# A change to a kernel

A Trainium2 kernel in raw Bass. Each change is traced through the code before it is run; then its result is given, and at the end why.

## The inputs

From the reference program:

~~~python
kernel_name = 'mk_adj_ffn_d1_adj_r2_506bd7'
_drawn_inputs = setup_inputs
def setup_inputs(seed: int=0):
    np.random.seed(seed)
    _w = jnp.asarray
    def _rec_inputs():
        import jax
        import jax.numpy as jnp
        _gk = jax.random.key(seed)
        x = -0.0002928 + 1 * jax.random.normal(jax.random.fold_in(_gk, 1), (128, 128, 128), jnp.float32)
        _a = jax.random.bernoulli(jax.random.fold_in(_gk, 2), 0.0625, (128, 128, 128))
        _a = jnp.logical_or(_a, jnp.swapaxes(_a, -1, -2))
        _a = jnp.logical_or(_a, jnp.eye(128, dtype=bool))
        adj = _a.astype(jnp.int32)
        return (x, adj)
    x, adj = _rec_inputs()
    def _L0_gnn_setup():
        import jax, jax.numpy as jnp
        import numpy as np
        key = jax.random.key(seed)
        k1, k2, k3, k4 = jax.random.split(key, 4)
        B, N, F, U = (8, 1024, 128, 128)
        x = jax.random.normal(k1, (B, N, F), dtype=jnp.float32)
        adj = jax.random.randint(k2, (B, N, N), 0, 2, dtype=jnp.int32)
        W_msg = jax.random.normal(k3, (F, U), dtype=jnp.float32) / np.sqrt(F)
        W_upd = jax.random.normal(k4, (F, U), dtype=jnp.float32) / np.sqrt(F)
        bias = jnp.zeros((U,), dtype=jnp.float32)
        return {'x': x, 'adj': adj, 'W_msg': W_msg, 'W_upd': W_upd, 'bias': bias}
    _L0_gnn_all = _L0_gnn_setup()
    _L0_gnn_in = {k: v for k, v in _L0_gnn_all.items() if k in ('W_msg', 'W_upd', 'bias')}
    del _L0_gnn_all
    def _L0_ffn_setup():
        import jax, jax.numpy as jnp
        import numpy as np
        B, T, D, H, E = (16, 2048, 128, 256, 8)
        key = jax.random.key(seed)
        ks = jax.random.split(key, 5)
        x = jax.random.normal(ks[0], (B, T, D), dtype=jnp.float32)
        gate_w = jax.random.normal(ks[1], (D, E), dtype=jnp.float32) * 0.02
        gate_b = jnp.zeros((E,), dtype=jnp.float32)
        W1 = jax.random.normal(ks[2], (E, D, H), dtype=jnp.float32) * 0.02
        b1 = jnp.zeros((E, H), dtype=jnp.float32)
        W2 = jax.random.normal(ks[3], (E, H, D), dtype=jnp.float32) * 0.02
        b2 = jnp.zeros((E, D), dtype=jnp.float32)
        return {'x': x, 'gate_w': gate_w, 'gate_b': gate_b, 'W1': W1, 'b1': b1, 'W2': W2, 'b2': b2}
    _L0_ffn_all = _L0_ffn_setup()
    _L0_ffn_in = {k: v for k, v in _L0_ffn_all.items() if k in ('gate_w', 'gate_b', 'W1', 'b1', 'W2', 'b2')}
    del _L0_ffn_all
    return {'x': x, 'adj': adj, 'L0_gnn_W_msg': _L0_gnn_in['W_msg'], 'L0_gnn_W_upd': _L0_gnn_in['W_upd'], 'L0_gnn_bias': _L0_gnn_in['bias'], 'L0_ffn_gate_w': _L0_ffn_in['gate_w'], 'L0_ffn_gate_b': _L0_ffn_in['gate_b'], 'L0_ffn_W1': _L0_ffn_in['W1'], 'L0_ffn_b1': _L0_ffn_in['b1'], 'L0_ffn_W2': _L0_ffn_in['W2'], 'L0_ffn_b2': _L0_ffn_in['b2']}
def setup_inputs(seed=0):
    import zlib
    import numpy as np
    out = dict(_drawn_inputs(seed))
    spreads = {'L0_gnn_bias': (0.0, 0.1),
     'L0_ffn_gate_b': (0.0, 0.593),
     'L0_ffn_b1': (0.0, 0.8),
     'L0_ffn_b2': (0.0, 0.44)}
    factors = {'L0_ffn_gate_w': 3.375, 'L0_ffn_W1': 7.88, 'L0_ffn_W2': 7.158}
    for name, (base, spread) in spreads.items():
        noise = np.random.default_rng([zlib.crc32(name.encode()), seed]).standard_normal(out[name].shape)
        drawn = base * np.exp(spread * noise) if base else spread * noise
        out[name] = jnp.asarray(drawn.astype(out[name].dtype))
    for name, factor in factors.items():
        out[name] = (out[name] * factor).astype(out[name].dtype)
    return out
~~~

## The kernel

This version passes the check below. Lines that stand in the diff are not repeated here, as marked.

~~~python
from contextlib import ExitStack
import concourse.bass as bass
from concourse import mybir
F32 = mybir.dt.float32
F32R = mybir.dt.float32r
ACT = mybir.ActivationFunctionType
ALU = mybir.AluOpType
AX = mybir.AxisListType
P = 128
GRAPHS = 128
G = 4
TOK = G * P
TILES = GRAPHS // G
E = 8
H = 256
HC = H // P
EPS = 1e-5
SLOTS = 4
LAG = 3
def wait(engine, sem, count):
    if not isinstance(count, int) or count > 0:
        engine.wait_ge(sem, count)
def inside(n):
    return not isinstance(n, int) or 0 <= n < TILES
def at_most(n, most):
    return min(n, most) if isinstance(n, int) else n
def every_tile(engine, tile):
    for i in range(-3, SLOTS):
        tile(i, i % SLOTS)
    with engine.Fori(SLOTS, TILES - 2 * SLOTS + 1, SLOTS) as first:
        for j in range(SLOTS):
            tile(first + j, j)
    for i in range(TILES - SLOTS, TILES + 1):
        tile(i, i % SLOTS)
def gnn_moe(nc, x, adj, w_msg, w_upd, gnn_bias, gate_w, gate_b, w1, b1, w2, b2, out, cw_dram):
    x_t = x.rearrange("(t g) n f -> t n g f", g=G)
    adj_t = adj.rearrange("(t g) i j -> t i g j", g=G)
    out_t = out.rearrange("(t g) n f -> t n g f", g=G)
    ctx = ExitStack()
    with ctx:
        def sb(name, shape, dt=F32):
            return ctx.enter_context(nc.sbuf_tensor(name, shape, dt))
        def pb(name, shape):
            return ctx.enter_context(nc.psum_tensor(name, shape, F32))
        def sem(name):
            return ctx.enter_context(nc.semaphore(name))
        w1_raw = sb("w1_raw", [P, E, H])
        w2_raw = sb("w2_raw", [P, E * HC, P])
        w1_hi = sb("w1_hi", [P, E, H], F32R)
        w1_lo = sb("w1_lo", [P, E, H], F32R)
        w2_hi = sb("w2_hi", [P, E * HC, P], F32R)
        w2_lo = sb("w2_lo", [P, E * HC, P], F32R)
        w_gnn = sb("w_gnn", [P, 2 * P])
        bias_rows = sb("bias_rows", [P, P])
        gate_raw = sb("gate_raw", [P, E])
        gate_hi = sb("gate_hi", [P, E], F32R)
        gate_lo = sb("gate_lo", [P, E], F32R)
        gate_b_rows = sb("gate_b_rows", [P, E])
        b1_cols = sb("b1_cols", [P, E * HC])
        b2_cols = sb("b2_cols", [P, E])
        ident = sb("ident", [P, P])
        euler = sb("euler", [P, G, E])
        neg_half = sb("neg_half", [P, G])
        rank = sb("rank", [P, G, E])
# ... lines 65 to 73 stand in the diff
        upd_bias = sb("upd_bias", [P, G, P])
        deg_max = sb("deg_max", [P, G])
        deg_pos = sb("deg_pos", [P, G])
        deg_inv = sb("deg_inv", [P, G])
        deg_scale = sb("deg_scale", [P, G])
# ... lines 79 to 85 stand in the diff
        xt_hi = sb("xt_hi", [P, SLOTS, TOK], F32R)
        xt_lo = sb("xt_lo", [P, SLOTS, TOK], F32R)
        mean_gap = sb("mean_gap", [P, G])
        mean_sum = sb("mean_sum", [P, G])
        sq_sum = sb("sq_sum", [P, G])
        gap_sq = sb("gap_sq", [P, G])
        sq_all = sb("sq_all", [P, G])
        logits = sb("logits", [P, G, E])
        top_logit = sb("top_logit", [P, G])
        below_top = sb("below_top", [P, G, E])
        powers = sb("powers", [P, G, E])
        total = sb("total", [P, G])
        inv_total = sb("inv_total", [P, G])
        keys = sb("keys", [P, 2, G, E])
        key = sb("key", [P, 2, G])
        chosen = sb("chosen", [P, 2, G, E])
        rest = sb("rest", [P, G, E])
        best_rest = sb("best_rest", [P, G])
        below_best = sb("below_best", [P, G, E])
        both = sb("both", [P, G, E])
        kept = sb("kept", [P, G, E])
        cw = sb("cw", [P, G, E])
        cw_t = sb("cw_t", [E, 2, TOK])
        cw_rows = sb("cw_rows", [P, 2, E, TOK])
        gel = sb("gel", [P, 2, HC, TOK])
        gel_hi = sb("gel_hi", [P, 4, HC, TOK], F32R)
        gel_lo = sb("gel_lo", [P, 4, HC, TOK], F32R)
        weighted = sb("weighted", [P, 4, TOK])
        acc = sb("acc", [P, 2, TOK])
        result = sb("result", [P, 2, G, P])
        ps_hid = pb("ps_hid", [P, HC, TOK])
        ps_y = pb("ps_y", [P, 2, TOK])
        ps_gnn = pb("ps_gnn", [P, G, 2 * P])
        ps_t = pb("ps_t", [P, G, P])
        ps_s = pb("ps_s", [P, TOK])
        xn1_ps = ps_gnn[:, 0:2].rearrange("p a (g t) -> p (a g) t", g=2)
        consts_in = sem("consts_in")
        w_in = sem("w_in")
        w_hi_ready = sem("w_hi_ready")
        w_ready = sem("w_ready")
        blank = sem("blank")
        consts_ready = sem("consts_ready")
        x_in = [sem(f"x_in{j}") for j in range(SLOTS)]
# ... lines 129 to 134 stand in the diff
        gnn_done = sem("gnn_done")
        msg_ready = sem("msg_ready")
        upd_ready = sem("upd_ready")
        agg_done = sem("agg_done")
        deg_step = sem("deg_step")
        pre_relu_ready = sem("pre_relu_ready")
        x2_ready = sem("x2_ready")
        stats2_step = sem("stats2_step")
        rstd2_ready = sem("rstd2_ready")
        xn2_ready = sem("xn2_ready")
        xn2_t_done = sem("xn2_t_done")
        xt_hi_ready = sem("xt_hi_ready")
        xt_ready = sem("xt_ready")
        gate_done = sem("gate_done")
        below_step = sem("below_step")
        choice_step = sem("choice_step")
        powers_ready = sem("powers_ready")
        route_step = sem("route_step")
        cw_t_done = sem("cw_t_done")
        cw_t_ready = sem("cw_t_ready")
        cw_stored = [sem(f"cw_stored{j}") for j in range(2)]
        cw_in = [sem(f"cw_in{j}") for j in range(2)]
        hid_done = sem("hid_done")
        gel_done = sem("gel_done")
        gel_hi_ready = sem("gel_hi_ready")
        gel_ready = sem("gel_ready")
        y_done = sem("y_done")
        y_used = sem("y_used")
        added = sem("added")
# ... lines 164 to 170 stand in the diff
        ROUTE = 4
        block = ctx.enter_context(nc.Block())
        @block.sync
        def _(sp):
            def load_x(n, j):
                wait(sp, x2_ready, n - SLOTS + 1)
                sp.dma_start(xs[:, j], x_t[n]).then_inc(x_in[j], 16)
            load_x(0, 0)
            sp.dma_start(w_gnn[:, 0:P], w_msg).then_inc(consts_in, 16)
            sp.dma_start(w_gnn[:, P:], w_upd).then_inc(consts_in, 16)
            sp.dma_start(bias_rows[:], gnn_bias.partition_broadcast(P)).then_inc(consts_in, 16)
            load_x(1, 1)
            sp.dma_start(gate_raw[:], gate_w).then_inc(consts_in, 16)
            sp.dma_start(gate_b_rows[:], gate_b.partition_broadcast(P)).then_inc(consts_in, 16)
            sp.dma_start(w1_raw[:], w1.rearrange("e d h -> d e h")).then_inc(w_in, 16)
            sp.dma_start(w2_raw[:], w2.rearrange("e (c h) d -> h (e c) d", c=HC)).then_inc(w_in, 16)
            with nc.allow_non_contiguous_dma(reason="12 KB of biases, once"):
                sp.dma_start(b1_cols[:], b1.rearrange("e (c h) -> h (e c)", c=HC)).then_inc(consts_in, 16)
                sp.dma_start(b2_cols[:], b2.rearrange("e d -> d e")).then_inc(consts_in, 16)
            load_x(2, 2)
            load_x(3, 3)
            def tile(i, j):
                if inside(i) and inside(i + SLOTS):
                    load_x(i + SLOTS, j)
                if inside(i - 1):
                    sp.wait_ge(result_ready, i)
                    sp.dma_start(out_t[i - 1], result[:, (j - 1) % 2]).then_inc(out_stored[(j - 1) % 2], 16)
                if inside(i + 1):
                    n, k = i + 1, (j + 1) % 2
                    sp.compute_val(n + 1)
                    sp.compute_val(E * (n - 1))
                    sp.wait_ge(cw_t_ready, n + 1)
                    sp.dma_start(cw_dram[n], cw_t[:, k]).then_inc(cw_stored[k], 16)
                    sp.wait_ge(cw_stored[k], 16 * (n // 2 + 1) if isinstance(n, int) else 8 * (n - k) + 16)
                    wait(sp, y_used, E * (n - 1))
                    sp.dma_start(cw_rows[:, k].rearrange("p e t -> p (e t)"),
                                 cw_dram[n].rearrange("e t -> (e t)").partition_broadcast(P))\
                      .then_inc(cw_in[k], 16)
            every_tile(sp, tile)
            for k in range(2):
                sp.wait_ge(out_stored[k], 16 * (TILES // 2))
        @block.gpsimd
        def _(pool):
            def load_adj(n, j):
                wait(pool, agg_done, n - SLOTS + 1)
                pool.dma_start(adjs[:, j], adj_t[n]).then_inc(adj_in[j], 16)
            for j in range(SLOTS):
                load_adj(j, j)
            nc.gpsimd.memset(neg_half[:], -0.5)
            nc.gpsimd.memset(ident[:], 0.0).then_inc(blank, 1)
            nc.gpsimd.memset(msg_rows[:, :, P:], 1.0)
            nc.gpsimd.memset(euler[:], 2.718281828459045)
            for e in range(E):
                nc.gpsimd.memset(rank[:, :, e:e + 1], float(E - e))
            pool.wait_ge(blank, 1)
            nc.gpsimd.affine_select(out=ident[:], in_=ident[:], compare_op=ALU.not_equal, fill=1.0, base=0,
                                    pattern=[[-1, P]], channel_multiplier=1).then_inc(consts_ready, 1)
            pool.wait_ge(consts_ready, 1)
            def inverse_deviation(n, stats_step, var, ready, rstd):
                pool.wait_ge(stats_step, STATS * (n + 1))
                nc.gpsimd.tensor_tensor(rstd[:], var[:], neg_half[:], ALU.pow).then_inc(ready, 1)
            def add(n, j, e):
                pool.wait_ge(y_used, E * n + e + 1)
                if e > 1:
                    pool.wait_ge(added, (E - 1) * n + e - 1)
# ... lines 236 to 243 stand in the diff
                        nc.gpsimd.tensor_tensor(powers[:], euler[:], below_top[:], ALU.pow).then_inc(powers_ready, 1)
                    if s == 4 and inside(i + 2):
                        inverse_deviation(i + 2, stats2_step, var2, rstd2_ready, rstd2)
                    if s == 6 and inside(i) and inside(i + SLOTS):
                        load_adj(i + SLOTS, j)
                    e = (s - LAG) % E
                    n, k = (i, j) if s >= LAG else (i - 1, j - 1)
                    if inside(n) and e > 0:
                        add(n, k, e)
            every_tile(pool, tile)
        @block.scalar
        def _(act):
            act.wait_ge(consts_in, 7 * 16)
            nc.scalar.activation(gate_hi[:], gate_raw[:], ACT.Copy).then_inc(w_hi_ready, 1)
            act.wait_ge(w_in, 2 * 16)
            nc.scalar.activation(w1_hi[:], w1_raw[:], ACT.Copy).then_inc(w_hi_ready, 1)
            nc.scalar.activation(w2_hi[:], w2_raw[:], ACT.Copy).then_inc(w_hi_ready, 1)
            def tile(i, j):
                for s in range(E):
                    if s == 0 and inside(i + 2):
                        n = i + 2
# ... lines 265 to 270 stand in the diff
                        wait(act, cw_stored[k], 16 * (n // 2) if isinstance(n, int) else 8 * (n - k))
                        nc.scalar.activation(cw_t[:, k], ps_s[0:E, :], ACT.Copy).then_inc(cw_t_ready, 1)
                    if s == 6 and inside(i + 2):
                        act.wait_ge(xn2_t_done, i + 3)
                        nc.scalar.activation(xt_hi[:, (j + 2) % SLOTS], ps_t[:].rearrange("p g t -> p (g t)"),
                                             ACT.Copy).then_inc(xt_hi_ready, 1)
                    if s == 7 and inside(i + 3):
                        n = i + 3
                        act.wait_ge(xn1_t_done, n + 1)
                        wait(act, gnn_done, n)
                        nc.scalar.activation(xn1_t[:], xn1_ps, ACT.Copy).then_inc(xn1_t_ready, 1)
                    if inside(i):
                        ex = E * i + s
                        wait(act, gel_ready, ex - 1)
                        for c in range(HC):
                            act.wait_ge(hid_done, HC * ex + c + 1)
                            nc.scalar.activation(gel[:, s % 2, c], ps_hid[:, c], ACT.Gelu,
                                                 bias=b1_cols[:, HC * s + c:HC * s + c + 1]).then_inc(gel_done, 1)
                        act.wait_ge(gel_done, HC * ex + HC)
                        wait(act, y_done, ex - 3)
                        nc.scalar.activation(gel_hi[:, s % 4], gel[:, s % 2], ACT.Copy).then_inc(gel_hi_ready, 1)
            every_tile(act, tile)
        @block.vector
        def _(dve):
            dve.wait_ge(w_hi_ready, 1)
            nc.vector.tensor_tensor(gate_lo[:], gate_raw[:], gate_hi[:].bitcast(F32), ALU.subtract).then_inc(w_ready, 1)
            def split_weights():
# ... lines 298 to 391 stand in the diff
            def weigh(n, j, e):
                if e == 0:
                    dve.wait_ge(cw_in[j % 2], 16 * (n // 2 + 1) if isinstance(n, int) else 8 * (n - j % 2) + 16)
                    wait(dve, result_t_done, n - 1)
                    to = acc[:, j % 2]
                else:
                    wait(dve, added, (E - 1) * n + e - (4 if e > 4 else 7 if e == 4 else 3))
                    to = weighted[:, e % 4]
# ... lines 400 to 457 stand in the diff
            dve.wait_ge(consts_ready, 1)
            every_tile(dve, tile)
        @block.tensor
        def _(pe):
            pe.wait_ge(consts_in, 7 * 16)
            pe.wait_ge(consts_ready, 1)
            def first_product(n, j, e):
                ex = E * n + e
                for c in range(HC):
                    wait(pe, gel_done, HC * (ex - 1) + c + 1)
                    cols = slice(c * P, c * P + P)
                    nc.tensor.matmul(ps_hid[:, c], w1_hi[:, e, cols], xt_hi[:, j], start=True, stop=False)
                    nc.tensor.matmul(ps_hid[:, c], w1_hi[:, e, cols], xt_lo[:, j], start=False, stop=False)
                    nc.tensor.matmul(ps_hid[:, c], w1_lo[:, e, cols], xt_hi[:, j], start=False, stop=True)\
                      .then_inc(hid_done, 1)
            def second_product(n, e):
                ex = E * n + e
                pe.wait_ge(gel_ready, ex + 1)
                wait(pe, y_used, ex - 1)
                for c in range(HC):
                    w = HC * e + c
                    nc.tensor.matmul(ps_y[:, e % 2], w2_hi[:, w], gel_hi[:, e % 4, c], start=c == 0, stop=False)
                    nc.tensor.matmul(ps_y[:, e % 2], w2_hi[:, w], gel_lo[:, e % 4, c], start=False, stop=False)
                    last = nc.tensor.matmul(ps_y[:, e % 2], w2_lo[:, w], gel_hi[:, e % 4, c],
                                            start=False, stop=c == HC - 1)
                last.then_inc(y_done, 1)
            def tile(i, j):
                j2 = (j + 2) % SLOTS
                if isinstance(i, int) and i == 0:
                    pe.wait_ge(w_ready, 3)
                for s in range(E):
                    if s == 0 and inside(i + 2):
                        n = i + 2
                        pe.wait_ge(xn1_t_ready, n + 1)
                        for g in range(G):
                            last = nc.tensor.matmul(ps_gnn[:, g], xn1_t[:, g], w_gnn[:], start=True, stop=True)
                        last.then_inc(gnn_done, 1)
                    if s == 0 and inside(i + 1):
                        n, k = i + 1, (j + 1) % SLOTS
                        pe.wait_ge(xt_ready, n + 1)
                        pe.wait_ge(w_ready, 1)
                        wait(pe, cw_t_ready, n)
                        for g in range(G):
                            at = slice(g * P, g * P + P)
                            to = ps_s[:, g * E:g * E + E]
                            nc.tensor.matmul(to, xt_hi[:, k, at], gate_hi[:], start=True, stop=False)
                            nc.tensor.matmul(to, xt_lo[:, k, at], gate_hi[:], start=False, stop=False)
                            last = nc.tensor.matmul(to, xt_hi[:, k, at], gate_lo[:], start=False, stop=True)
                        last.then_inc(gate_done, 1)
                    if s == 2 and inside(i + 2):
                        n = i + 2
                        pe.wait_ge(adj_in[j2], 16 * (n // SLOTS + 1) if isinstance(n, int) else 4 * (n - j2) + 16)
                        pe.wait_ge(upd_ready, n + 1)
                        for g in range(G):
                            last = nc.tensor.matmul(ps_gnn[:, g, 0:P + 1], adjs[:, j2, g], msg_rows[:, g],
                                                    start=True, stop=True)
                        last.then_inc(agg_done, 1)
                    if s == 4 and inside(i - 1):
                        n, k = i - 1, (j - 1) % 2
                        pe.wait_ge(added, (E - 1) * (n + 1))
                        pe.wait_ge(xt_ready, at_most(n + 3, TILES))
                        wait(pe, result_ready, n)
                        for g in range(G):
                            last = nc.tensor.transpose(ps_t[:, g], acc[:, k, g * P:g * P + P], ident[:])
                        last.then_inc(result_t_done, 1)
                    if s == 5 and inside(i + 1):
                        n = i + 1
                        pe.wait_ge(route_step, ROUTE * (n + 1))
                        for g in range(G):
                            last = nc.tensor.transpose(ps_s[0:E, g * P:g * P + P], cw[:, g], ident[:])
                        last.then_inc(cw_t_done, 1)
                    if s == 6 and inside(i + 2):
                        n = i + 2
                        pe.wait_ge(xn2_ready, n + 1)
                        wait(pe, result_ready, i)
                        for g in range(G):
                            last = nc.tensor.transpose(ps_t[:, g], xn2[:, g], ident[:])
# ... lines 535 to 541 stand in the diff
                        last.then_inc(xn1_t_done, 1)
                    if inside(i):
                        first_product(i, j, s)
                    e = (s - LAG) % E
                    n = i if s >= LAG else i - 1
                    if inside(n):
                        second_product(n, e)
            every_tile(pe, tile)
_INS = ["x", "adj", "L0_gnn_W_msg", "L0_gnn_W_upd", "L0_gnn_bias", "L0_ffn_gate_w", "L0_ffn_gate_b",
        "L0_ffn_W1", "L0_ffn_b1", "L0_ffn_W2", "L0_ffn_b2"]
def kernel(**inputs):
    import numpy as np
    import concourse.bacc as bacc
    from concourse.bass_utils import run_bass_kernel_spmd as run
    nc = bacc.Bacc("TRN2", target_bir_lowering=False, num_devices=1)
    arrays, args = {}, []
    for name in _INS:
        a = np.ascontiguousarray(inputs[name])
        arrays[f"in_{name}"] = a
        args.append(nc.dram_tensor(f"in_{name}", a.shape, mybir.dt.from_np(a.dtype), kind="ExternalInput").ap())
    out = nc.dram_tensor("out", (GRAPHS, P, P), F32, kind="ExternalOutput").ap()
    cw_dram = nc.dram_tensor("cw_dram", (TILES, E, TOK), F32, kind="Internal").ap()
    gnn_moe(nc, *args, out, cw_dram)
    return run(nc, [arrays], core_ids=[0]).results[0]["out"]
~~~

## The check

Each version is built for the chip and then run in the instruction-level simulator with its race detector on. The run must end, and the outputs must be finite and agree with the reference within bounds. A version can fail by a data race, a semaphore race, a deadlock, NaN or inf, wrong values, a read of memory that it has not written, or a refusal by the build. The simulator fills memory that was never written with NaN and refuses most reads of bytes that still belong to an earlier tile.

## Change 1, to the kernel above

~~~diff
--- before.py
+++ after.py
@@ -65,9 +65,10 @@
         xs = sb("xs", [P, SLOTS, G, P])
         adjs = sb("adjs", [P, SLOTS, G, P])
         stats1 = sb("stats1", [P, G, 6])
-        mean1 = sb("mean1", [P, G])
+        neg_mean1 = sb("neg_mean1", [P, G])
         var1 = sb("var1", [P, G])
         rstd1 = sb("rstd1", [P, G])
+        shift1 = sb("shift1", [P, G])
         xn1 = sb("xn1", [P, G, P])
         xn1_t = sb("xn1_t", [P, G, P])
         msg_rows = sb("msg_rows", [P, G, P + 1])
@@ -79,7 +80,7 @@
         pre_relu = sb("pre_relu", [P, G, P])
         x2 = sb("x2", [P, SLOTS, G, P])
         stats2 = sb("stats2", [P, G, 6])
-        mean2 = sb("mean2", [P, G])
+        neg_mean2 = sb("neg_mean2", [P, G])
         var2 = sb("var2", [P, G])
         rstd2 = sb("rstd2", [P, G])
         xn2 = sb("xn2", [P, G, P])
@@ -129,6 +130,7 @@
         adj_in = [sem(f"adj_in{j}") for j in range(SLOTS)]
         stats1_step = sem("stats1_step")
         rstd1_ready = sem("rstd1_ready")
+        shift1_ready = sem("shift1_ready")
         xn1_ready = sem("xn1_ready")
         xn1_t_done = sem("xn1_t_done")
         xn1_t_ready = sem("xn1_t_ready")
@@ -164,7 +166,7 @@
         result_t_done = sem("result_t_done")
         result_ready = sem("result_ready")
         out_stored = [sem(f"out_stored{j}") for j in range(2)]
-        STATS = 6
+        STATS = 8
         DEG = 4
         BELOW = 3
         CHOICE = 10
@@ -236,8 +238,10 @@
                 nc.gpsimd.tensor_tensor(acc[:, j % 2], acc[:, j % 2], weighted[:, e % 4], ALU.add).then_inc(added, 1)
             def tile(i, j):
                 for s in range(E):
-                    if s == 0 and inside(i + 3):
+                    if s == 1 and inside(i + 3):
                         inverse_deviation(i + 3, stats1_step, var1, rstd1_ready, rstd1)
+                        pool.wait_ge(rstd1_ready, i + 4)
+                        nc.gpsimd.tensor_tensor(shift1[:], neg_mean1[:], rstd1[:], ALU.mult).then_inc(shift1_ready, 1)
                     if s == 1 and inside(i + 1):
                         pool.wait_ge(below_step, BELOW * (i + 2))
                         wait(pool, route_step, ROUTE * (i + 1))
@@ -265,6 +269,13 @@
                         act.wait_ge(gnn_done, n + 1)
                         wait(act, agg_done, n)
                         nc.scalar.activation(msg_rows[:, :, 0:P], ps_gnn[:, :, 0:P], ACT.Copy).then_inc(msg_ready, 1)
+                    if 3 <= s < 3 + G and inside(i + 3):
+                        g, j3 = s - 3, (j + 3) % SLOTS
+                        if g == 0:
+                            act.wait_ge(shift1_ready, i + 4)
+                            wait(act, xn1_t_done, i + 3)
+                        nc.scalar.activation(xn1[:, g], xs[:, j3, g], ACT.Identity, bias=shift1[:, g:g + 1],
+                                             scale=rstd1[:, g:g + 1]).then_inc(xn1_ready, 1)
                     if s == 5 and inside(i + 1):
                         n, k = i + 1, (j + 1) % 2
                         act.wait_ge(cw_t_done, n + 1)
@@ -298,94 +309,105 @@
                 dve.wait_ge(w_hi_ready, 3)
                 nc.vector.tensor_tensor(w1_lo[:], w1_raw[:], w1_hi[:].bitcast(F32), ALU.subtract).then_inc(w_ready, 1)
                 nc.vector.tensor_tensor(w2_lo[:], w2_raw[:], w2_hi[:].bitcast(F32), ALU.subtract).then_inc(w_ready, 1)
-            def statistics(n, rows, step, stats, mean, var):
+            def row_statistics(rows, step, stats):
                 for g in range(G):
                     last = nc.vector.bn_stats(stats[:, g], rows[:, g])
                 last.then_inc(step, 1)
-                half, mean_e, mean_o, sq_e, sq_o = P // 2, stats[:, :, 1], stats[:, :, 4], stats[:, :, 2], stats[:, :, 5]
+            def means(n, step, stats, neg_mean):
+                mean_e, mean_o, sq_e, sq_o = stats[:, :, 1], stats[:, :, 4], stats[:, :, 2], stats[:, :, 5]
                 dve.wait_ge(step, STATS * n + 1)
                 nc.vector.tensor_tensor(mean_gap[:], mean_e, mean_o, ALU.subtract).then_inc(step, 1)
                 nc.vector.tensor_tensor(mean_sum[:], mean_e, mean_o, ALU.add).then_inc(step, 1)
-                nc.vector.tensor_tensor(sq_sum[:], sq_e, sq_o, ALU.add)
+                nc.vector.tensor_tensor(sq_sum[:], sq_e, sq_o, ALU.add).then_inc(step, 1)
                 dve.wait_ge(step, STATS * n + 2)
-                nc.vector.scalar_tensor_tensor(gap_sq[:], mean_gap[:], half / 2.0, mean_gap[:], ALU.mult, ALU.mult)\
+                nc.vector.scalar_tensor_tensor(gap_sq[:], mean_gap[:], P / 4.0, mean_gap[:], ALU.mult, ALU.mult)\
                   .then_inc(step, 1)
                 dve.wait_ge(step, STATS * n + 3)
-                nc.vector.tensor_scalar(mean[:], mean_sum[:], 0.5, None, ALU.mult)
-                dve.wait_ge(step, STATS * n + 4)
+                nc.vector.tensor_scalar(neg_mean[:], mean_sum[:], -0.5, None, ALU.mult).then_inc(step, 1)
+            def squares(n, step):
+                dve.wait_ge(step, STATS * n + 5)
                 nc.vector.tensor_tensor(sq_all[:], sq_sum[:], gap_sq[:], ALU.add).then_inc(step, 1)
-                dve.wait_ge(step, STATS * n + 5)
+            def variances(n, step, var):
+                dve.wait_ge(step, STATS * n + 7)
                 nc.vector.tensor_scalar(var[:], sq_all[:], 1.0 / P, EPS, ALU.mult, ALU.add).then_inc(step, 1)
-            def normalise(rows, mean, rstd, normed):
+            def normalise(rows, neg_mean, rstd, normed):
                 for g in range(G):
-                    last = nc.vector.tensor_scalar(normed[:, g], rows[:, g], mean[:, g:g + 1], rstd[:, g:g + 1],
-                                                   ALU.subtract, ALU.mult)
+                    last = nc.vector.tensor_scalar(normed[:, g], rows[:, g], neg_mean[:, g:g + 1], rstd[:, g:g + 1],
+                                                   ALU.add, ALU.mult)
                 return last
             def over_experts(column):
                 return column.unsqueeze(2).to_broadcast([P, G, E])
-            def below_maximum(n):
+            def biased_logits(n):
                 dve.wait_ge(gate_done, n + 1)
                 nc.vector.tensor_tensor(logits[:], ps_s[:, 0:G * E].rearrange("p (g e) -> p g e", e=E),
                                         gate_b_rows[:].unsqueeze(1).to_broadcast([P, G, E]),
                                         ALU.add).then_inc(below_step, 1)
+            def maximum(n):
                 dve.wait_ge(below_step, BELOW * n + 1)
                 nc.vector.tensor_reduce(top_logit[:], logits[:], AX.X, ALU.max).then_inc(below_step, 1)
+            def below_maximum(n):
                 dve.wait_ge(below_step, BELOW * n + 2)
                 nc.vector.tensor_tensor(below_top[:], logits[:], over_experts(top_logit[:]),
                                         ALU.subtract).then_inc(below_step, 1)
-            def first_choice(n):
-                at = CHOICE * n
+            def first_keys(n):
+                dve.wait_ge(below_step, BELOW * (n + 1))
                 nc.vector.scalar_tensor_tensor(keys[:, 0], below_top[:], 0.0, rank[:], ALU.is_ge, ALU.mult)\
                   .then_inc(choice_step, 1)
-                dve.wait_ge(choice_step, at + 1)
-                nc.vector.tensor_reduce(key[:, 0], keys[:, 0], AX.X, ALU.max).then_inc(choice_step, 1)
-                dve.wait_ge(choice_step, at + 2)
-                nc.vector.tensor_tensor(chosen[:, 0], keys[:, 0], over_experts(key[:, 0]), ALU.is_equal)\
+            def second_keys(n):
+                dve.wait_ge(choice_step, CHOICE * n + 6)
+                nc.vector.scalar_tensor_tensor(keys[:, 1], below_best[:], 0.0, rank[:], ALU.is_ge, ALU.mult)\
                   .then_inc(choice_step, 1)
-                dve.wait_ge(choice_step, at + 3)
+            def highest_key(n, k):
+                dve.wait_ge(choice_step, CHOICE * n + (7 if k else 1))
+                nc.vector.tensor_reduce(key[:, k], keys[:, k], AX.X, ALU.max).then_inc(choice_step, 1)
+            def mark(n, k):
+                dve.wait_ge(choice_step, CHOICE * n + (8 if k else 2))
+                nc.vector.tensor_tensor(chosen[:, k], keys[:, k], over_experts(key[:, k]), ALU.is_equal)\
+                  .then_inc(choice_step, 1)
+            def leave_first(n):
+                dve.wait_ge(choice_step, CHOICE * n + 3)
                 nc.vector.scalar_tensor_tensor(rest[:], chosen[:, 0], -3e38, below_top[:], ALU.mult, ALU.add)\
                   .then_inc(choice_step, 1)
-                dve.wait_ge(choice_step, at + 4)
+            def best_of_rest(n):
+                dve.wait_ge(choice_step, CHOICE * n + 4)
                 nc.vector.tensor_reduce(best_rest[:], rest[:], AX.X, ALU.max).then_inc(choice_step, 1)
-            def second_choice(n):
-                at = CHOICE * n
-                dve.wait_ge(choice_step, at + 5)
+            def below_best_of_rest(n):
+                dve.wait_ge(choice_step, CHOICE * n + 5)
                 nc.vector.tensor_tensor(below_best[:], rest[:], over_experts(best_rest[:]), ALU.subtract)\
                   .then_inc(choice_step, 1)
-                dve.wait_ge(choice_step, at + 6)
-                nc.vector.scalar_tensor_tensor(keys[:, 1], below_best[:], 0.0, rank[:], ALU.is_ge, ALU.mult)\
-                  .then_inc(choice_step, 1)
-                dve.wait_ge(choice_step, at + 7)
-                nc.vector.tensor_reduce(key[:, 1], keys[:, 1], AX.X, ALU.max).then_inc(choice_step, 1)
-                dve.wait_ge(choice_step, at + 8)
-                nc.vector.tensor_tensor(chosen[:, 1], keys[:, 1], over_experts(key[:, 1]), ALU.is_equal)\
-                  .then_inc(choice_step, 1)
-                dve.wait_ge(choice_step, at + 9)
+            def both_choices(n):
+                dve.wait_ge(choice_step, CHOICE * n + 9)
                 nc.vector.tensor_tensor(both[:], chosen[:, 0], chosen[:, 1], ALU.add).then_inc(choice_step, 1)
-            def combine_weights(n):
+            def totals(n):
                 dve.wait_ge(powers_ready, n + 1)
                 nc.vector.tensor_reduce(total[:], powers[:], AX.X, ALU.add).then_inc(route_step, 1)
+            def keep_chosen(n):
                 dve.wait_ge(choice_step, CHOICE * (n + 1))
                 nc.vector.tensor_tensor(kept[:], both[:], powers[:], ALU.mult).then_inc(route_step, 1)
+            def invert_totals(n):
                 dve.wait_ge(route_step, ROUTE * n + 1)
                 nc.vector.reciprocal(inv_total[:], total[:]).then_inc(route_step, 1)
+            def combine_weights(n):
                 dve.wait_ge(route_step, ROUTE * n + 3)
                 wait(dve, cw_t_done, n)
                 nc.vector.tensor_tensor(cw[:], kept[:], over_experts(inv_total[:]), ALU.mult).then_inc(route_step, 1)
-            def graph_output(n, j):
+            def degrees(n):
                 dve.wait_ge(agg_done, n + 1)
-                deg = ps_gnn[:, :, P]
-                nc.vector.tensor_scalar(deg_max[:], deg, 1.0, None, ALU.max).then_inc(deg_step, 1)
-                nc.vector.tensor_scalar(deg_pos[:], deg, 0.0, None, ALU.is_gt).then_inc(deg_step, 1)
+                nc.vector.tensor_scalar(deg_max[:], ps_gnn[:, :, P], 1.0, None, ALU.max).then_inc(deg_step, 1)
+                nc.vector.tensor_scalar(deg_pos[:], ps_gnn[:, :, P], 0.0, None, ALU.is_gt).then_inc(deg_step, 1)
+            def invert_degrees(n):
                 dve.wait_ge(deg_step, DEG * n + 1)
                 nc.vector.reciprocal(deg_inv[:], deg_max[:]).then_inc(deg_step, 1)
+            def message_scale(n):
                 dve.wait_ge(deg_step, DEG * n + 3)
                 nc.vector.tensor_tensor(deg_scale[:], deg_inv[:], deg_pos[:], ALU.mult).then_inc(deg_step, 1)
+            def mean_messages(n):
                 dve.wait_ge(deg_step, DEG * n + 4)
                 for g in range(G):
                     last = nc.vector.scalar_tensor_tensor(pre_relu[:, g], ps_gnn[:, g, 0:P], deg_scale[:, g:g + 1],
                                                           upd_bias[:, g], ALU.mult, ALU.add)
                 last.then_inc(pre_relu_ready, 1)
+            def graph_output(n, j):
                 dve.wait_ge(pre_relu_ready, n + 1)
                 nc.vector.scalar_tensor_tensor(x2[:, j], pre_relu[:], 0.0, xs[:, j], ALU.max, ALU.add)\
                   .then_inc(x2_ready, 1)
@@ -400,58 +422,122 @@
                 dve.wait_ge(y_done, E * n + e + 1)
                 nc.vector.scalar_tensor_tensor(to, ps_y[:, e % 2], b2_cols[:, e:e + 1], cw_rows[:, j % 2, e],
                                                ALU.add, ALU.mult).then_inc(y_used, 1)
+            def split_hidden(i, e):
+                dve.wait_ge(gel_hi_ready, E * i + e + 1)
+                nc.vector.tensor_tensor(gel_lo[:, e % 4], gel[:, e % 2], gel_hi[:, e % 4].bitcast(F32),
+                                        ALU.subtract).then_inc(gel_ready, 1)
             def tile(i, j):
                 j2, j3 = (j + 2) % SLOTS, (j + 3) % SLOTS
-                for s in range(E):
-                    if s == 0 and inside(i + 3):
-                        m = i + 3
-                        dve.wait_ge(x_in[j3], 16 * (m // SLOTS + 1) if isinstance(m, int) else 4 * (m - j3) + 16)
-                        statistics(m, xs[:, j3], stats1_step, stats1, mean1, var1)
-                    if s == 1 and inside(i + 1):
-                        below_maximum(i + 1)
-                    if s == 1 and inside(i + 2):
-                        dve.wait_ge(msg_ready, i + 3)
-                        nc.vector.tensor_tensor(upd_bias[:], ps_gnn[:, :, P:],
-                                                bias_rows[:].unsqueeze(1).to_broadcast([P, G, P]),
-                                                ALU.add).then_inc(upd_ready, 1)
-                    if s == 2 and inside(i + 1):
-                        dve.wait_ge(below_step, BELOW * (i + 2))
-                        first_choice(i + 1)
-                    if s == 3 and inside(i + 2):
-                        graph_output(i + 2, j2)
-                    if s == 3 and inside(i + 1):
-                        second_choice(i + 1)
-                    if s == 4 and inside(i + 2):
-                        dve.wait_ge(x2_ready, i + 3)
-                        statistics(i + 2, x2[:, j2], stats2_step, stats2, mean2, var2)
-                    if s == 4 and inside(i + 1):
-                        combine_weights(i + 1)
-                    if s == 5 and inside(i + 2):
-                        dve.wait_ge(rstd2_ready, i + 3)
-                        wait(dve, xn2_t_done, i + 2)
-                        normalise(x2[:, j2], mean2, rstd2, xn2).then_inc(xn2_ready, 1)
-                    if s == 5 and inside(i - 1):
-                        m, q = i - 1, (j - 1) % SLOTS
-                        dve.wait_ge(result_t_done, m + 1)
-                        wait(dve, out_stored[q % 2], 16 * (m // 2) if isinstance(m, int) else 8 * (m - q % 2))
-                        nc.vector.tensor_tensor(result[:, q % 2], ps_t[:], x2[:, q], ALU.add).then_inc(result_ready, 1)
-                    if s == 6 and inside(i + 3):
-                        dve.wait_ge(rstd1_ready, i + 4)
-                        wait(dve, xn1_t_done, i + 3)
-                        normalise(xs[:, j3], mean1, rstd1, xn1).then_inc(xn1_ready, 1)
-                    if s == 7 and inside(i + 2):
-                        dve.wait_ge(xt_hi_ready, i + 3)
-                        nc.vector.tensor_tensor(xt_lo[:, j2], ps_t[:].rearrange("p g t -> p (g t)"),
-                                                xt_hi[:, j2].bitcast(F32), ALU.subtract).then_inc(xt_ready, 1)
-                    e = (s - LAG) % E
-                    n, k = (i, j) if s >= LAG else (i - 1, (j - 1) % SLOTS)
-                    if inside(n):
-                        weigh(n, k, e)
-                    if inside(i):
-                        ex = E * i + s
-                        dve.wait_ge(gel_hi_ready, ex + 1)
-                        nc.vector.tensor_tensor(gel_lo[:, s % 4], gel[:, s % 2], gel_hi[:, s % 4].bitcast(F32),
-                                                ALU.subtract).then_inc(gel_ready, 1)
+                runs, route, graph, norm = inside(i), inside(i + 1), inside(i + 2), inside(i + 3)
+                last, q = inside(i - 1), (j - 1) % SLOTS
+                x_count = 16 * ((i + 3) // SLOTS + 1) if isinstance(i, int) else 4 * (i + 3 - j3) + 16
+                out_count = 16 * ((i - 1) // 2) if isinstance(i, int) else 8 * (i - 1 - q % 2)
+                if norm:
+                    dve.wait_ge(x_in[j3], x_count)
+                    row_statistics(xs[:, j3], stats1_step, stats1)
+                if last:
+                    weigh(i - 1, q, 5)
+                if norm:
+                    means(i + 3, stats1_step, stats1, neg_mean1)
+                if runs:
+                    split_hidden(i, 0)
+                if route:
+                    biased_logits(i + 1)
+                if norm:
+                    squares(i + 3, stats1_step)
+                if route:
+                    maximum(i + 1)
+                if norm:
+                    variances(i + 3, stats1_step, var1)
+                if route:
+                    below_maximum(i + 1)
+                if graph:
+                    dve.wait_ge(msg_ready, i + 3)
+                    nc.vector.tensor_tensor(upd_bias[:], ps_gnn[:, :, P:],
+                                            bias_rows[:].unsqueeze(1).to_broadcast([P, G, P]),
+                                            ALU.add).then_inc(upd_ready, 1)
+                if last:
+                    weigh(i - 1, q, 6)
+                if route:
+                    first_keys(i + 1)
+                if runs:
+                    split_hidden(i, 1)
+                if route:
+                    highest_key(i + 1, 0)
+                if last:
+                    weigh(i - 1, q, 7)
+                if route:
+                    mark(i + 1, 0)
+                if runs:
+                    split_hidden(i, 2)
+                if graph:
+                    degrees(i + 2)
+                if route:
+                    leave_first(i + 1)
+                if graph:
+                    invert_degrees(i + 2)
+                if route:
+                    best_of_rest(i + 1)
+                if graph:
+                    message_scale(i + 2)
+                if route:
+                    below_best_of_rest(i + 1)
+                if graph:
+                    mean_messages(i + 2)
+                if route:
+                    second_keys(i + 1)
+                if runs:
+                    weigh(i, j, 0)
+                if graph:
+                    graph_output(i + 2, j2)
+                if route:
+                    highest_key(i + 1, 1)
+                if runs:
+                    split_hidden(i, 3)
+                if graph:
+                    dve.wait_ge(x2_ready, i + 3)
+                    row_statistics(x2[:, j2], stats2_step, stats2)
+                if route:
+                    mark(i + 1, 1)
+                    totals(i + 1)
+                if graph:
+                    means(i + 2, stats2_step, stats2, neg_mean2)
+                if route:
+                    both_choices(i + 1)
+                    invert_totals(i + 1)
+                if graph:
+                    squares(i + 2, stats2_step)
+                if route:
+                    keep_chosen(i + 1)
+                if graph:
+                    variances(i + 2, stats2_step, var2)
+                if runs:
+                    weigh(i, j, 1)
+                if route:
+                    combine_weights(i + 1)
+                if runs:
+                    split_hidden(i, 4)
+                if last:
+                    dve.wait_ge(result_t_done, i)
+                    wait(dve, out_stored[q % 2], out_count)
+                    nc.vector.tensor_tensor(result[:, q % 2], ps_t[:], x2[:, q], ALU.add).then_inc(result_ready, 1)
+                if graph:
+                    dve.wait_ge(rstd2_ready, i + 3)
+                    wait(dve, xn2_t_done, i + 2)
+                    normalise(x2[:, j2], neg_mean2, rstd2, xn2).then_inc(xn2_ready, 1)
+                if runs:
+                    weigh(i, j, 2)
+                    split_hidden(i, 5)
+                if runs:
+                    weigh(i, j, 3)
+                    split_hidden(i, 6)
+                if graph:
+                    dve.wait_ge(xt_hi_ready, i + 3)
+                    nc.vector.tensor_tensor(xt_lo[:, j2], ps_t[:].rearrange("p g t -> p (g t)"),
+                                            xt_hi[:, j2].bitcast(F32), ALU.subtract).then_inc(xt_ready, 1)
+                if runs:
+                    weigh(i, j, 4)
+                    split_hidden(i, 7)
                 if isinstance(i, int) and i == -2:
                     split_weights()
             dve.wait_ge(consts_in, 7 * 16)
@@ -535,7 +621,7 @@
                         last.then_inc(xn2_t_done, 1)
                     if s == 7 and inside(i + 3):
                         n = i + 3
-                        pe.wait_ge(xn1_ready, n + 1)
+                        pe.wait_ge(xn1_ready, G * (n + 1))
                         wait(pe, pre_relu_ready, n)
                         for g in range(G):
                             last = nc.tensor.transpose(xn1_ps[:, g], xn1[:, g], ident[:])
~~~

### Trace

1. Hunks in order.
 - `mean1` becomes `neg_mean1`; `shift1` [P,4] is new (16 bytes per partition). `mean2` becomes `neg_mean2`.
 - New semaphore `shift1_ready`; `STATS` goes from 6 to 8.
 - Pool: the first deviation moves from s=0 to s=1, followed by a product `shift1 = neg_mean1 * rstd1`.
 - ACT: four `Identity` activations at s=3..6 write `xn1`, each incrementing `xn1_ready`.
 - DVE: `statistics` is split into four functions, the routing and degree chains into single operations, and `tile` is rewritten as an interleaved list. `normalise` of `xn1`, with `dve.wait_ge(rstd1_ready, i + 4)` and its `xn1_t_done` wait, leaves DVE.
 - PE: waits for `xn1_ready` at `G * (n + 1)`.

2. Count of `STATS`. `row_statistics` gives 1, mean gap 2, mean sum 3, `sq_sum` 4, `gap_sq` 5, `neg_mean` 6, `sq_all` 7, `var` 8. `gap_sq` waits for 2, `neg_mean` for 3, `squares` for 5 and `variances` for 7, each covering its inputs. For n=0 the Pool wait is 8, for n=1 it is 16. The counts agree with `STATS = 8`.

3. Routing counts. `below_step` goes 1, 2, 3 per tile. `choice_step` goes keys 1, key 2, chosen 3, rest 4, best 5, below 6, keys 7, key 8, chosen 9, both 10; the waits 1..9 match. `route_step` in the new order is totals 1, inverse 2, kept 3, `cw` 4. `invert_totals` waits for 1 and `combine_weights` for 3, so both inputs are finished. `DEG` is max 1, pos 2, inverse 3, scale 4; those waits match too.

4. Scratch shared by both statistics. `mean_gap`, `mean_sum`, `sq_sum`, `gap_sq` and `sq_all` serve stats1 and stats2. In the list stats1 reaches `variances` (which waits for 7) before stats2 reaches `means`, so one use is closed before the next. No mixing occurs.

5. New operands. The ACT instruction takes `shift1[:, g:g + 1]` as bias and `rstd1[:, g:g + 1]` as scale, both [P,1] in SBUF. The Trainium skill's ScalarE page allows per-partition pointer operands for both and computes `func(scale * in + bias)`, giving `x*rstd - mean*rstd`, the normalised value. The Pool product has SBUF operands only. Legal, and the arithmetic holds.

6. Does ACT read `xs` before its load? ACT waits only for `shift1_ready`, but that follows the Pool wait for `stats1_step`, which follows DVE's `x_in` wait. The four increments of `xn1_ready` per tile give 4(n+1), which PE waits for. The overwrite of `xn1` is held by `wait(act, xn1_t_done, i + 3)`, the count after tile n-1. Closed.

7. Which ordering went with the removed DVE block? Formerly `dve.wait_ge(rstd1_ready, i + 4)` at s=6 kept DVE from starting the next tile's statistics before Pool had read `var1`. Now `neg_mean1` also has a reader on Pool. The question: does some other wait hold DVE's next write of `neg_mean1` and `var1` behind Pool's reads?

8. Middle trip, i=10. Pool reads `neg_mean1` for n=13 in tile 10. DVE's `split_hidden(10, 7)` waits for `gel_hi_ready` 88, which ACT issues at s=7, after its `xn1` activations and its wait for `shift1_ready` 14. ACT is strict FIFO by the Trainium skill's PSUM page, so DVE in tile 11 writes `neg_mean1` after that read. Closed for every i >= 0.

9. Trip i=-1 after i=-2. In tile -2, Pool computes `shift1` for n=1 at s=1 and `rstd2` at s=4; DVE waits for `rstd2_ready` 1 at `normalise`. It also waits for `xt_hi_ready` 1, issued by ACT at s=6 behind all four `xn1` activations of that tile, themselves behind `shift1_ready` 2. So tile -1's write of `neg_mean1` is ordered.

10. Trip i=-2 after i=-3. In tile -3 only `norm` is true (n=0): `runs`, `route`, `graph` and `last` are false. DVE issues `row_statistics`, `means(0)`, `squares(0)`, `variances(0)` and nothing else. Tile -2 starts with `dve.wait_ge(x_in[j3], x_count)`: j=2, j3=1, count 16, for a load issued by `load_x(1, 1)` with no wait on Pool. Then `row_statistics` and `means(1, ...)` follow. Its waits are `stats1_step` 9, 10, 11, all DVE's own increments. It then writes `neg_mean1[:]`.

11. The other side: Pool in tile -3 at s=1 waits for `stats1_step` 8, runs the power on `var1`, waits for `rstd1_ready` 1 and reads `neg_mean1` for n=0. No increment by Pool or by anything after it (`shift1_ready`, `xn1_ready`, `xn1_t_done`) is waited for by DVE before step 10's write. `split_hidden` and `msg_ready`, which closed the other trips, come later or are absent. `split_weights` is at the end of tile -2. So the write of `neg_mean1` for graph group 1 and Pool's read for group 0 are unordered.

12. The same gap covers `var1`: `variances(1)` waits for `stats1_step` 15, again DVE's own, while Pool's power for n=0 may still read it. It also covers `rstd1` and `shift1`: in tile -2 Pool waits only for `stats1_step` 16 before rewriting `rstd1`, while ACT may still read it as scale for n=0.

13. Could the new order deadlock? At i >= 0, ACT s=3 needs `shift1_ready`, Pool s=1 needs `variances`, and DVE reaches that after `split_hidden(i, 0)`, which needs only ACT s=0. `weigh(i - 1, 7)` stands before `split_hidden(i, 2)` and needs PE s=2, which needs ACT s=1. `weigh(i, 1)` follows `variances` of stats2, which Pool awaits at s=4 before its add. PE s=4 needs `added` from `weigh(i - 1, 7)`, already earlier on DVE. No cycle appears.

14. PSUM. `biased_logits` reads `ps_s` after `gate_done`; PE's later `cw` transpose waits for `route_step`, downstream of it. `mean_messages` finishes before PE's s=7 transposes, which wait for `pre_relu_ready`. `result` reads `ps_t` before PE's s=6 write, held by `result_ready`. Nothing new collides.

15. Weighing. The counts, operands and steady state hold. The prologue lacks any order between DVE's second write of `neg_mean1` (and `var1`) and Pool's first reads, on every schedule and at the start of the run. Wrong values could follow from it, but the race detector should meet the unordered pair first. The forecast is a data race in tile -2.

Verdict before the run: it fails with a data race (chance of passing: 6 in 100).

### Result

The version failed with a data race.

~~~text
RaceCondition: Single-core race (core 0)
READ(neg_mean1) without proper synchronization with prior op WRITE(neg_mean1) which is DVE instruction #21, but this READ is only synchronized with DVE instructions through #12.
Prior Instruction I-2131 : DVE TensorScalarPtr wait:S[stats1_step]>=11 out=[dt.float32@neg_mean1_set:[[4, 128], [1, 4]]] in=[dt.float32@mean_sum_set:[[4, 128], [1, 4]], -0.5] op0=AluOpType.mult reverse0=False op1=AluOpType.bypass reverse1=False apply_transpose=False is_tensor_scalar_addr=False is_scalar_tensor_tensor=False is_tensor_tensor_scan=False negate_second_output=False  update:S[stats1_step]++1
Current Instruction I-278 :  PL TensorTensor wait:S[rstd1_ready]>=1 out=[dt.float32@shift1_set:[[4, 128], [1, 4]]] in=[dt.float32@neg_mean1_set:[[4, 128], [1, 4]], dt.float32@rstd1_set:[[4, 128], [1, 4]]] op=AluOpType.mult  update:S[shift1_ready]++1
~~~

## Trying a fix

Step 11 found this: the prior write, `stats1_step` >= 11, is DVE's `neg_mean1` for n=1; the current read, `rstd1_ready` >= 1, is Pool's for n=0. Waiting on `xn1_ready` before `means` also closes step 12's `var1`, `rstd1` and `shift1`, since Pool's next power follows DVE's `variances`.

~~~diff
--- before.py
+++ after.py
@@ -439,4 +439,5 @@
                     weigh(i - 1, q, 5)
                 if norm:
+                    wait(dve, xn1_ready, G * (i + 3))
                     means(i + 3, stats1_step, stats1, neg_mean1)
                 if runs:
~~~

For n=1 DVE waits for 4, the last ACT read of group 0, itself behind Pool's `shift1`; n=0 needs no wait. From i=-1 on, `xt_hi_ready` or `gel_hi_ready` in the preceding DVE tile already lies behind the same ACT instructions, so no cycle is added. All counted increments come from ACT in order. The remaining risks are one more register-held count in the loop and a second race in the rewritten list that the first one hid. Chance of passing: 86 in 100.

The patched version passed the check.

The run confirms the `neg_mean1` pair ordered and shows no second fault; it was not run on a chip. The patch cures the fault. It gives up, in tile -2, the overlap of `means(1, ...)` with ACT's normalisation of group 0 and with the `w_in` wait ahead of that. Pool, before `inverse_deviation`, is another place for the `rstd1` and `shift1` order.

## Why change 1 failed

A buffer that another engine reads may be rewritten only after a wait that covers that read, directly or through a chain of waits. The rule follows from the code and the Trainium skill's overview: engines run in parallel, ordered only by semaphores. In the earlier kernel Pool never read the mean, and DVE's wait before `normalise` held back the next statistics; the change removed both protections. A chip could take group 1's mean into group 0's shift; that is not run.

The trace in hindsight. The forecast was right. Steps 10 and 11 decided it: tile -2 against tile -3. One clause of step 11 is false: `msg_ready` closed none of the other trips, which steps 8 and 9 close by `split_hidden`, `rstd2_ready` and `xt_hi_ready`; in tile -2 the `msg_ready` wait comes after the writes. The forecast does not rest on that clause. The result confirms the `neg_mean1` pair. The `var1`, `rstd1` and `shift1` gaps of step 12 are not named by the message; they follow from the code, and the patched version has none of them: its one DVE wait on `xn1_ready` covers all three. Step 13's finding of no cycle fits the patched version, which ran to the end with one more wait. The closures of step 8 (the middle trips) and step 9 (a prologue trip) rest on printed lines.

To carry over. When a step moves from one engine to another, list the waits that left with it and, for each buffer that the new engine reads or writes, find the wait, or the chain of waits, that holds the next write behind the last read. Run this for the prologue trips as well, where the steady-state work that supplies the order is switched off.
